# A change to a kernel

A Trainium2 kernel in raw Bass for eight cores. Each change is traced through the code before it is run; then its result is given, and at the end why.

## The inputs

From the reference program:

~~~python
kernel_name = 'mk_sandwich_d1_jaxref_1024_83c07e'
def setup_inputs(seed: int = 0):
    np.random.seed(seed)
    _w = jnp.asarray
    def _L0_attn_setup():
        import jax, jax.numpy as jnp
        import numpy as np
        D_MODEL = 1024
        NUM_HEADS = 16
        WINDOW = 128
        DISP = WINDOW // 2
        SHIFTED = True
        NEG = -9000000000000000.0
        def _create_mask(w):
            m = np.ones((w, w), dtype=np.float32)
            m[:DISP, -DISP:] = 0.0
            m[-DISP:, :DISP] = 0.0
            return jnp.asarray(m)
        key = jax.random.key(seed)
        ks = jax.random.split(key, 5)
        b, s, d = (4, 8192, D_MODEL)
        sc = 1.0 / np.sqrt(d)
        return {'x': jax.random.normal(ks[0], (b, s, d), jnp.float32), 'w_qkv': jax.random.normal(ks[1], (d, 3 * d), jnp.float32) * sc, 'b_qkv': jax.random.normal(ks[2], (3 * d,), jnp.float32) * 0.02, 'w_o': jax.random.normal(ks[3], (d, d), jnp.float32) * sc, 'b_o': jax.random.normal(ks[4], (d,), jnp.float32) * 0.02}
    _L0_attn_in = _L0_attn_setup()
    def _L0_ffn_setup():
        import jax, jax.numpy as jnp
        import numpy as np
        B, S, D = (2, 2048, 1024)
        I = 512
        E = 16
        TOP_K = 2
        def _mlp(x, wg, wu, wd):
            return jnp.einsum('bsi,id->bsd', jax.nn.silu(x @ wg) * (x @ wu), wd)
        key = jax.random.key(seed)
        ks = jax.random.split(key, 10)
        sc_d = 1.0 / np.sqrt(D)
        sc_i = 1.0 / np.sqrt(I)
        return {'x': jax.random.normal(ks[0], (B, S, D), dtype=jnp.float32), 'gate_w': jax.random.normal(ks[1], (D, E), dtype=jnp.float32) * sc_d, 'gate_b': jnp.zeros((E,), dtype=jnp.float32), 'shared_wg': jax.random.normal(ks[2], (D, I), dtype=jnp.float32) * sc_d, 'shared_wu': jax.random.normal(ks[3], (D, I), dtype=jnp.float32) * sc_d, 'shared_wd': jax.random.normal(ks[4], (I, D), dtype=jnp.float32) * sc_i, 'experts_wg': jax.random.normal(ks[5], (E, D, I), dtype=jnp.float32) * sc_d, 'experts_wu': jax.random.normal(ks[6], (E, D, I), dtype=jnp.float32) * sc_d, 'experts_wd': jax.random.normal(ks[7], (E, I, D), dtype=jnp.float32) * sc_i}
    _L0_ffn_in = _L0_ffn_setup()
    _d = {
        "L0_attn_x": _L0_attn_in["x"],
        "L0_attn_w_qkv": _L0_attn_in["w_qkv"],
        "L0_attn_b_qkv": _L0_attn_in["b_qkv"],
        "L0_attn_w_o": _L0_attn_in["w_o"],
        "L0_attn_b_o": _L0_attn_in["b_o"],
        "L0_ffn_gate_w": _L0_ffn_in["gate_w"],
        "L0_ffn_gate_b": _L0_ffn_in["gate_b"],
        "L0_ffn_shared_wg": _L0_ffn_in["shared_wg"],
        "L0_ffn_shared_wu": _L0_ffn_in["shared_wu"],
        "L0_ffn_shared_wd": _L0_ffn_in["shared_wd"],
        "L0_ffn_experts_wg": _L0_ffn_in["experts_wg"],
        "L0_ffn_experts_wu": _L0_ffn_in["experts_wu"],
        "L0_ffn_experts_wd": _L0_ffn_in["experts_wd"],
    }
    _x0 = _d["L0_attn_x"]
    _d["L0_attn_x"] = jax.random.normal(jax.random.fold_in(jax.random.key(seed), 1), (8, 4096, 1024), dtype=_x0.dtype)
    del _x0
    return _d
~~~

## The kernel

This version passes the check below. Parts that the changes do not touch are left out, as marked.

~~~python
from contextlib import ExitStack
import numpy as np
import concourse.bass as bass
import concourse.mybir as mybir
F32 = mybir.dt.float32
HALF = mybir.dt.float16
I32 = mybir.dt.int32
U8 = mybir.dt.uint8
NPHALF = np.float16
AF = mybir.ActivationFunctionType
ALU = mybir.AluOpType
AX = mybir.AxisListType
D = 1024
NE = 16
DI = 512
NQ = 2
ST = 128 * NQ
NSEG = 2 * NQ
NSLOT = 4
NCH = 24
NX = 7
GB = 4
C_REV, C_THR, C_LOW = 0, 16, 48
NCF = 304
NJ = 80
NOH = 6
OB = 4
WBLOCKS = (0, 2, 1, 3, 4, 5)
NWST = 4
SH_SLOT = (NE + 1) % NSLOT
NYB = 5
NXB = 6
NOB = 3
def build(ntok):
    nc = bass.Bass("TRN2", target_bir_lowering=False)
    NT = ntok // 128
    NG = NT // NQ
    NTILE = 2 * NT + NE - 1
    NSTEP = NTILE - NSLOT + 1
    NPT = NT - 2 * NQ
    NSB = 16
    EARLY = [0, 2, 0, 4, 0, 6] + [4 * (gi % 2) for gi in range(6, NSB)]
    NSH = NT
    xh = nc.dram_tensor("x", [ntok, D], F32, kind="ExternalInput")
    wqkv = nc.dram_tensor("wqkv", [6, 128, 8, 512], F32, kind="ExternalInput")
    wo = nc.dram_tensor("wo", [128, 8, D], F32, kind="ExternalInput")
    gatew = nc.dram_tensor("gatew", [D, NE], F32, kind="ExternalInput")
    swg = nc.dram_tensor("swg", [128, 8 * DI], F32, kind="ExternalInput")
    swu = nc.dram_tensor("swu", [128, 8 * DI], F32, kind="ExternalInput")
    swd = nc.dram_tensor("swd", [128, 4 * D], F32, kind="ExternalInput")
    ewg = nc.dram_tensor("ewg", [NE, 128, 8 * DI], F32, kind="ExternalInput")
    ewu = nc.dram_tensor("ewu", [NE, 128, 8 * DI], F32, kind="ExternalInput")
    ewd = nc.dram_tensor("ewd", [NE, 128, 4 * D], F32, kind="ExternalInput")
    bqk = nc.dram_tensor("bqk", [128, 16], F32, kind="ExternalInput")
    bvcol = nc.dram_tensor("bvcol", [128, 8], F32, kind="ExternalInput")
    borow = nc.dram_tensor("borow", [1, D], F32, kind="ExternalInput")
    gbrow = nc.dram_tensor("gbrow", [1, NE], F32, kind="ExternalInput")
    consth = nc.dram_tensor("consth", [128, 512 + ntok // 128], HALF, kind="ExternalInput")
    constf = nc.dram_tensor("constf", [128, NCF], F32, kind="ExternalInput")
    outh = nc.dram_tensor("out", [ntok, D], F32, kind="ExternalOutput")
    x2h = nc.dram_tensor("x2h", [ntok, D], F32)
    z2h = nc.dram_tensor("z2h", [ntok, D], HALF)
    yh = nc.dram_tensor("yh", [NTILE * 128, D], F32)
    scr = nc.dram_tensor("scr", [NE + 1, 128, NCH * 512], HALF)
# ... lines 65 to 68 left out
    def sb(name, shape, dt, stack=ctx):
        return stack.enter_context(nc.sbuf_tensor(name, shape, dt))
    def sem(name):
        return ctx.enter_context(nc.semaphore(name))
# ... lines 73 to 126 left out
    rr = sb("rr", [128, 8], F32, ctx_a)
    glr = sb("glr", [128, 2, GB * NQ, NE], F32, ctx_a)
    gl = sb("gl", [128, GB * NQ, NE], F32, ctx_a)
    ge = sb("ge", [128, GB * NQ, NE], F32, ctx_a)
    m1 = sb("m1", [128, GB * NQ], F32, ctx_a)
    m2 = sb("m2", [128, GB * NQ], F32, ctx_a)
    mi = sb("mi", [128, GB * NQ], F32, ctx_a)
    den = sb("den", [128, GB * NQ], F32, ctx_a)
    cnt = sb("cnt", [128, NT, NE], HALF, ctx_a)
    cum = sb("cum", [128, NT + 1, NE], HALF, ctx_a)
# ... lines 137 to 186 left out
    psa = ctx.enter_context(nc.psum_tensor("PSA", [128, 8, 512], F32))
    PS = psa.ap()
    PSH = psa.ap().bitcast(HALF)
# ... lines 190 to 242 left out
    s_t2 = sem("s_t2")
    s_gl = sem("s_gl")
    s_z2 = sem("s_z2")
    s_yfm = sem("s_yfm")
# ... lines 247 to 256 left out
    s_ptev = sem("s_ptev")
    s_x2 = sem("s_x2")
    s_glb = sem("s_glb")
    s_cnt = sem("s_cnt")
# ... lines 261 to 274 left out
    def kpf(s):
        return s.rearrange("(k p) f -> p k f", p=128)
    def flat(t):
        return t.rearrange("p a b -> p (a b)")
    def rows(dram, t, n):
        return dram[128 * t:128 * (t + n), :].rearrange("(q p) d -> p q d", p=128)
    def n_of(j, ring):
        return j // ring + 1
    def prog_gpsimd(gp):
# ... lines 284 to 293 left out
        def convert(e, lo, src):
            return gp.dma_start(out=scr[e][:, lo:lo + 4096].rearrange("p (a f) -> p a f", f=2048),
                                in_=src.rearrange("p (a f) -> p a f", f=2048))
# ... lines 297 to 299 left out
        for e in range(NE):
            s_conv = s_conv0 if e < NSLOT else s_conv1
            if e == NE - 2:
                gp.wait_ge(s_shw, 16)
            elif e == NE - 1:
                gp.wait_ge(s_w0[0], 16)
            elif e >= 1:
                gp.wait_ge(s_x2, NQ * e)
            convert(e, 0, ewg[e]).then_inc(s_conv, 16)
            convert(e, 4096, ewu[e]).then_inc(s_conv, 16)
# ... lines 310 to 321 left out
        def fetch(t):
            gp.indirect_dma_start(
                out=y1b[:, t % NYB, :], out_offset=None, in_=yh[:, :],
                in_offset=bass.IndirectOffsetOnAxis(ap=posi[:, 0, t:t + 1], axis=0)).then_inc(s_y1[t % NYB], 16)
            gp.indirect_dma_start(
                out=y2b[:, t % NYB, :], out_offset=None, in_=yh[:, :],
                in_offset=bass.IndirectOffsetOnAxis(ap=posi[:, 1, t:t + 1], axis=0)).then_inc(s_y2[t % NYB], 16)
# ... lines 329 to 338 left out
    def prog_sync(sp):
        def load_x(t):
            sp.dma_start(out=xr[:, t % NX, :], in_=xh[128 * t:128 * (t + 1), :]
                         ).then_inc(s_x[t % NX], 16)
        def load_w(b):
            if b >= NWST:
                sp.wait_ge(s_wcd, b - NWST + 1)
                sp.wait_ge(s_wca, b - NWST + 1)
            sp.dma_start(out=wst[:, b % NWST, :, :], in_=wqkv[WBLOCKS[b]]
                         ).then_inc(s_wst[b % NWST], 16)
# ... lines 349 to 365 left out
        def z1_transpose(t):
            g, q = t // NQ, t % NQ
            sp.wait_ge(s_z1, t + 1)
            if g >= 2:
                sp.wait_ge(s_v, 4 * (g - 1))
            else:
                sp.wait_ge(s_wcd, 6)
                sp.wait_ge(s_wca, 6)
            sp.dma_start_transpose(out=z1_fm[g % 2][:, :, 128 * q:128 * q + 128],
                                   in_=z1_tm[:, q, :]).then_inc(s_z1d[q], 16)
        for t in range(NQ, 3 * NQ):
            z1_transpose(t)
        for t in range(NT):
# ... lines 379 to 383 left out
            if t == NT - NQ:
                sp.wait_ge(s_conv0, 16 * 3 * NSLOT)
                sp.dma_start(out=wslot[:, 1, :].bitcast(HALF), in_=scr[0]).then_inc(s_w0[0], 16)
            sp.wait_ge(s_x2, t + 1)
            sp.dma_start(out=x2h[128 * t:128 * (t + 1), :], in_=xr[:, t % NX, :]
                         ).then_inc(s_x2st[t % 4], 16)
# ... lines 390 to 396 left out
            if t + NX < NT:
                sp.wait_ge(s_x2st[t % 4], 16 * n_of(t, 4))
                load_x(t + NX)
            if t % NQ == NQ - 1 and t + 3 * NQ < NT:
                for q in range(NQ):
                    z1_transpose(t + 2 * NQ + 1 + q)
# ... lines 403 to 442 left out
        def load_x2(t):
            sp.dma_start(out=x2b[:, t % NXB, :], in_=x2h[128 * t:128 * (t + 1), :]
                         ).then_inc(s_x2l[t % NXB], 16)
# ... lines 446 to 455 left out
    def prog_tensor(pe):
        def mm8(out, lhs, rhs):
            last = None
            for kc in range(8):
                last = pe.matmul(out, lhs(kc), rhs(kc), start=(kc == 0), stop=(kc == 7))
            return last
        def z1_tr(t):
            pe.wait_ge(s_z1, t + 1)
            if t == 0:
                pe.wait_ge(s_cst, 32)
            else:
                pe.wait_ge(s_z1fm, t)
            for c in range(8):
                last = pe.transpose(PSH[:, 4, 128 * c:128 * c + 128],
                                    z1_tm[:, t % 2, 128 * c:128 * c + 128], ids)
            last.then_inc(s_tr1, 1)
        def qk(g, c):
            if c == 0 and g == 0:
                pe.wait_ge(s_z1fm, NQ)
            elif c == 0:
                for q in range(NQ):
                    pe.wait_ge(s_z1d[q], 16 * g)
            if c >= 2:
                pe.wait_ge(s_qkev, 16 * g + 2 * c - 2)
            elif g >= 1:
                pe.wait_ge(s_vev, 4 * (g - 1) + 3 + c)
            for which in range(2):
                off = 1024 * which + 128 * c
                last = mm8(PS[:, c % 2, ST * which:ST * which + ST],
                           lambda kc: wqkv_sb[:, kc, off:off + 128], lambda kc: z1_fm[g % 2][:, kc, :])
            last.then_inc(s_qk, 1)
        def v_half(g, vi):
            half, q = vi // 2, vi % 2
            if vi < 2:
                pe.wait_ge(s_qkev, 16 * g + 14 + 2 * vi)
            else:
                pe.wait_ge(s_vev, 4 * g + vi - 1)
            mm8(PS[:, vi % 2, :], lambda kc: z1_fm[g % 2][:, kc, 128 * q:128 * q + 128],
                lambda kc: wqkv_sb[:, kc, 2048 + 512 * half:2048 + 512 * half + 512]
                ).then_inc(s_v, 1)
        def scores(g, p):
            pe.wait_ge(s_qkev, 16 * g + 4 * p + 4)
            if 4 * g + p >= 2:
                pe.wait_ge(s_sub, 4 * g + p - 1)
            b = 2 + p % 2
            for ci in range(2):
                c = 2 * p + ci
                for s in range(NSEG):
                    o = ST * ci + 64 * s
                    pe.matmul(PS[0:64, b, o:o + 64],
                              qf[0:64, c, 64 * s:64 * s + 64], kf[0:64, c, 64 * s:64 * s + 64],
                              start=True, stop=True, tile_position=(0, 0))
                    last = pe.matmul(PS[64:128, b, o:o + 64],
                                     qf[64:128, c, 64 * s:64 * s + 64],
                                     kf[64:128, c, 64 * s:64 * s + 64],
                                     start=True, stop=True, tile_position=(64, 64))
            last.then_inc(s_s, 1)
        def p_tr(g, p):
            pe.wait_ge(s_p, 4 * g + p + 1)
            if g == NG - 1 and p == 3:
                pe.wait_ge(s_yfm, 1)
            elif 4 * g + p >= 1:
                pe.wait_ge(s_ptev, 4 * g + p)
            else:
                pe.wait_ge(s_z1fm, NQ)
            for blk in range(4):
                last = pe.transpose(PSH[:, 4, 128 * blk:128 * blk + 128],
                                    psb[:, p % 2, 128 * blk:128 * blk + 128], ids)
            last.then_inc(s_pt, 1)
        def pv(g, p, parity):
            if parity == 0:
                pe.wait_ge(s_ptev, 4 * g + p + 1)
                if p == 0:
                    pe.wait_ge(s_vev, 4 * (g + 1))
                if 4 * g + p >= 1:
                    pe.wait_ge(s_of, 4 * g + p)
            else:
                pe.wait_ge(s_pva, 4 * g + p + 1)
            for ci in range(2):
                c = 2 * p + ci
                for s in range(parity, NSEG, 2):
                    tq = s // 2
                    for hp in range(2):
                        last = pe.matmul(
                            PS[64 * hp:64 * hp + 64, 5, ST * ci + 64 * s:ST * ci + 64 * s + 64],
                            vt[64 * parity:64 * parity + 64, tq,
                               128 * c + 64 * hp:128 * c + 64 * hp + 64],
                            pts[64 * parity:64 * parity + 64, p % 2,
                                ST * ci + 128 * tq + 64 * hp:ST * ci + 128 * tq + 64 * hp + 64],
                            start=True, stop=True, tile_position=(64 * parity, 64 * hp))
            last.then_inc(s_pva if parity == 0 else s_pv, 1)
        def out_proj(t, jh):
            g, q = t // NQ, t % NQ
            bank = 6 if t + 1 < NT else 2
            if jh == 0:
                pe.wait_ge(s_of, 4 * (g + 1))
                if t == 0:
                    pe.wait_ge(s_bob, 1)
                elif t + 1 < NT:
                    pe.wait_ge(s_x2, t)
                else:
                    pe.wait_ge(s_sh, 2)
                if q == 0 and g >= 1:
                    pe.wait_ge(s_gl, g)
            pe.matmul(PS[:, bank + jh, :], esel[:, :], bobs[:, 512 * jh:512 * jh + 512],
                      start=True, stop=False)
            for c in range(8):
                last = pe.matmul(PS[:, bank + jh, :], of[:, c, 128 * q:128 * q + 128],
                                 wo_sb[:, c, 512 * jh:512 * jh + 512], start=False,
                                 stop=(c == 7))
            if jh == 1:
                last.then_inc(s_wo, 1)
        def z2_tr(t):
            pe.wait_ge(s_z2, t + 1)
            g, q = t // NQ, t % NQ
            bank = 4 if t + NQ < NT else 7
            if g + 1 < NG:
                pe.wait_ge(s_ptev, 4 * (g + 1) + 3 + q)
            elif q == 0:
                pe.wait_ge(s_x2, t + 1)
            else:
                pe.wait_ge(s_yfm, t - NPT)
            for c in range(8):
                last = pe.transpose(PSH[:, bank, 128 * c:128 * c + 128],
                                    z2_tm[:, t % 2, 128 * c:128 * c + 128], ids)
            last.then_inc(s_tr2, 1)
        def gate(g):
            if NQ * g < NPT:
                for q in range(NQ):
                    pe.wait_ge(s_z2d[q], 16 * (g + 1))
            else:
                pe.wait_ge(s_yfm, NQ * (g + 1) - NPT)
            pe.wait_ge(s_x2, NQ * (g + 1))
            if g == 0:
                pe.wait_ge(s_gw, 16)
            for q in range(NQ):
                t = NQ * g + q
                last = mm8(PS[:, 6, NE * q:NE * q + NE],
                           lambda kc: z2_fm[:, t // 4, kc, 128 * (t % 4):128 * (t % 4) + 128],
                           lambda kc: gatew_sb[:, kc, :])
            last.then_inc(s_gate, 1)
        z1_tr(0)
        z1_tr(1)
        def have_w(n):
            pe.wait_ge(s_wcd, n)
            pe.wait_ge(s_wca, n)
        have_w(2)
        for c in range(4):
            qk(0, c)
        have_w(4)
        for c in range(4, 8):
            qk(0, c)
        have_w(5)
        v_half(0, 0)
        v_half(0, 1)
        have_w(6)
        v_half(0, 2)
        v_half(0, 3)
        def shared_up(gi, slot, bank, halves=(0, 1)):
            sg, i = gi // 4, gi % 4
            for which in halves:
                base = 8192 * which + 256 * i
                last = mm8(PS[:, bank + which, :],
                           lambda k: wslot[:, slot, base + 1024 * k:base + 1024 * k + 256].bitcast(HALF),
                           lambda k: z2_fm[:, sg, k, :])
            if 1 in halves:
                last.then_inc(s_su, 1)
        def shared_early(gi, halves=(0, 1)):
            if gi == 0:
                pe.wait_ge(s_vev, 4 * NG)
                pe.wait_ge(s_shw, 16)
            elif EARLY[gi] in EARLY[:gi]:
                pe.wait_ge(s_sh, gi - EARLY[gi - 1::-1].index(EARLY[gi]))
            elif EARLY[gi] == 2:
                pe.wait_ge(s_sub, 4 * NG)
            elif EARLY[gi] == 4:
                pe.wait_ge(s_of, 4 * NG)
                pe.wait_ge(s_yfm, NT - NQ - NPT)
            else:
                pe.wait_ge(s_gl, NG)
                pe.wait_ge(s_yfm, NT - NPT)
            shared_up(gi, 0, EARLY[gi], halves)
        for i in range(NG + 1):
            now, nxt, prv = i < NG, i + 1 < NG, i >= 1
            a = NQ * (i - 1)
            if not now:
                break
            if now:
                scores(i, 0)
                scores(i, 1)
            if prv:
                out_proj(a, 0)
                out_proj(a, 1)
            if now:
                p_tr(i, 0)
            if nxt:
                qk(i + 1, 0)
                qk(i + 1, 1)
            if now:
                scores(i, 2)
                pv(i, 0, 0)
            if nxt:
                qk(i + 1, 2)
            if now:
                pv(i, 0, 1)
            if prv:
                out_proj(a + 1, 0)
            if now:
                p_tr(i, 1)
            if prv:
                out_proj(a + 1, 1)
            if i + 1 == NG:
                shared_early(0)
            if now:
                scores(i, 3)
                pv(i, 1, 0)
            if nxt:
                qk(i + 1, 3)
            if now:
                pv(i, 1, 1)
            if nxt:
                qk(i + 1, 4)
            if now:
                p_tr(i, 2)
            if i + 1 == NG:
                shared_early(1)
            if nxt:
                qk(i + 1, 5)
            if now:
                pv(i, 2, 0)
            if i + 1 == NG:
                z2_tr(a)
            if nxt:
                qk(i + 1, 6)
            if now:
                pv(i, 2, 1)
                p_tr(i, 3)
            if nxt:
                qk(i + 1, 7)
            if now:
                pv(i, 3, 0)
            if nxt:
                v_half(i + 1, 0)
            if now:
                pv(i, 3, 1)
            if i + 1 == NG:
                z2_tr(a + 1)
            if nxt:
                v_half(i + 1, 1)
                v_half(i + 1, 2)
                v_half(i + 1, 3)
            if prv:
                gate(i - 1)
            if i == 0:
                pe.wait_ge(s_bvm, 1)
                pe.wait_ge(s_wo_ld, 16)
                for jh in range(2):
                    last = mm8(PS[:, 6 + jh, :], lambda c: bvm[:, c, :],
                               lambda c: wo_sb[:, c, 512 * jh:512 * jh + 512])
                last.then_inc(s_bmm, 1)
        out_proj(NT - 2, 0)
        out_proj(NT - 2, 1)
        out_proj(NT - 1, 0)
        out_proj(NT - 1, 1)
        shared_early(2)
        shared_early(3)
        z2_tr(NT - 2)
        shared_early(4, (0,))
        z2_tr(NT - 1)
        shared_early(4, (1,))
        gate(NG - 1)
        shared_early(5)
        pe.wait_ge(s_cnt, NG // GB + 1)
        pe.matmul(PS[:, 2, :], ustr, flat(cnt[:, :, :]), start=True, stop=False)
        pe.matmul(PS[:, 2, :], ones, flat(cum[:, 0:NT, :]), start=False, stop=True)
        pe.matmul(PS[:, 3, 0:NE], ones, cum[:, NT, :], start=True, stop=True).then_inc(s_rank, 1)
        def token_of_row(n):
            pe.wait_ge(s_oh, n + 1)
            for q in range(OB):
                t = (OB * n + q) % NT
                lhs = oh_row[:, n % NOH, q, :]
                last = pe.matmul(PS[:, 6, 0:NJ], lhs, oh_val[:, n % NOH, q, :],
                                 start=(OB * n + q == 0), stop=(OB * n + q == 2 * NT - 1))
                if t >= 16:
                    last = pe.matmul(PS[:, 7, 0:NJ], lhs, oh_til[:, n % NOH, q, :],
                                     start=(OB * n + q == 16), stop=(OB * n + q == 2 * NT - 1))
            last.then_inc(s_ix, 1)
        for gi in range(6, NSB):
            shared_early(gi)
            if 9 <= gi <= 13:
                for n in range(3 * (gi - 9), 3 * (gi - 8)):
                    token_of_row(n)
            if gi == 13:
                token_of_row(15)
        r_slot = pe.alloc_register("r_slot")
        pe.wait_ge(s_tbl, 1)
        def z_tr(j):
            pe.wait_ge(s_zg[j % 4], 16 * n_of(j, 4))
            if j >= 1:
                pe.wait_ge(s_zfm, j)
            else:
                pe.wait_ge(s_sh, NSB)
            for c in range(8):
                last = pe.transpose(PSH[:, 0, 128 * c:128 * c + 128],
                                    zt[:, j % 4, 128 * c:128 * c + 128], ids)
            last.then_inc(s_zt, 1)
        def weights_of(j):
            pe.reg_load(r_slot, t_slot[0:1, j:j + 1])
            return pe.snap(r_slot, min_val=0, max_val=NSLOT - 1)
        def chunk(v_slot, i):
            ch = wslot[:, bass.ds(v_slot, 1), 1024 * i:1024 * (i + 1)]
            return ch.rearrange("p a f -> p (a f)").bitcast(HALF)
        def address_of(mm):
            return bass.RegisterHandle(mm.ins.ins[0].regref, pe.engine)
        def up_first(j, v_slot):
            pe.wait_ge(s_zfm, j + 1)
            if j < NSLOT:
                for s in range(j + 1):
                    pe.wait_ge(s_w0[s], 16)
            else:
                pe.wait_ge(s_wg[(j - NSLOT) % NSLOT], 16 * n_of(j - NSLOT, NSLOT))
            if j >= 2:
                pe.wait_ge(s_h, j - 1)
            first = None
            for k in range(4):
                for which in range(2):
                    mm = pe.matmul(PS[:, 2 + 2 * (j % 2) + which, :],
                                   zfm[:, j % 2, 128 * k:128 * k + 128],
                                   chunk(v_slot, 8 * which + k), start=(k == 0), stop=False)
                    first = first or address_of(mm)
                    pe.free_register(address_of(mm))
            return first
        def up_second(j, v_slot):
            for k in range(4, 8):
                for which in range(2):
                    mm = pe.matmul(PS[:, 2 + 2 * (j % 2) + which, :],
                                   zfm[:, j % 2, 128 * k:128 * k + 128],
                                   chunk(v_slot, 8 * which + k), start=False, stop=(k == 7))
                    pe.free_register(address_of(mm))
            mm.then_inc(s_up, 1)
        def h_tr(j):
            pe.wait_ge(s_h, j + 1)
            if j >= 1:
                pe.wait_ge(s_hfm, j)
            for i in range(4):
                last = pe.transpose(PSH[:, 1, 128 * i:128 * i + 128],
                                    hb[:, j % 2, 128 * i:128 * i + 128], ids)
            last.then_inc(s_ht, 1)
        def down(j, v_slot):
# ... lines 805 to 809 left out
            if j >= 1:
                pe.wait_ge(s_yd, j)
                pe.wait_ge(s_ya, j)
            else:
                pe.wait_ge(s_idx, 1)
            for half in range(2):
                for i in range(4):
# ... lines 817 to 819 left out
                    pe.free_register(address_of(mm))
                mm.then_inc(s_dn0 if half == 0 else s_dn, 1)
        def forget(v_slot, first):
            n = int(first.name.split("_")[-1])
            pe.free_register(bass.RegisterHandle(f"PE_tmp_{n - 2}", pe.engine))
            pe.free_register(v_slot.val)
# ... lines 826 to 867 left out
    def prog_scalar(act):
        def norm(stage, t, rs, nm, src, dst):
            k = 2 * stage + t % 2
            act.wait_ge(s_var[stage], t + 1)
            act.activation(out=rs, in_=mva[:, k, 1:2], func=AF.Ln, bias=epsc[:, 0:1], scale=1.0)
            act.drain()
            act.activation(out=rs, in_=rs, func=AF.Exp, scale=-0.5)
            act.drain()
            act.activation(out=nm, in_=ngm[:, k:k + 1], func=AF.Identity, bias=0.0, scale=rs)
            act.drain()
            return act.activation(out=dst, in_=src, func=AF.Identity, bias=nm, scale=rs)
        def ln1(t):
            if t >= 2 * NQ:
                act.wait_ge(s_z1d[t % 2], 16 * (t // 2 - 1))
            elif t >= NQ:
                act.wait_ge(s_tr1, t - 1)
            norm(0, t, rsa[:, t % 2:t % 2 + 1], nma[:, t % 2:t % 2 + 1],
                 xr[:, t % NX, :], z1_tm[:, t % 2, :]).then_inc(s_z1, 1)
        def ln2(t):
            bank = 6 if t + 1 < NT else 2
            ps = PS[:, bank:bank + 2, :].rearrange("p a b -> p (a b)")
            norm(1, t, rsa[:, 2 + t % 2:3 + t % 2], nma[:, 2 + t % 2:3 + t % 2], ps, ps
                 ).then_inc(s_t2, 1)
        def ln3(t):
            if t >= 2:
                act.wait_ge(s_z2st[t % 2], 16 * (t // 2))
                if t - 2 < NPT:
                    act.wait_ge(s_z2d[t % 2], 16 * (t // 2))
                else:
                    act.wait_ge(s_tr2, t - 1 - NPT)
            norm(2, t, rstd3[:, t:t + 1], nmr3[:, t:t + 1], xr[:, t % NX, :], z2_tm[:, t % 2, :]
                 ).then_inc(s_z2, 1)
        def copy(out, src):
            return act.activation(out=out, in_=src, func=AF.Identity, bias=0.0, scale=1.0)
        def z1_evac(t):
            act.wait_ge(s_tr1, t + 1)
            copy(z1_fm0[:, :, 128 * (t % 2):128 * (t % 2) + 128],
                 PSH[:, 4, :].rearrange("p (a c) -> p a c", c=128)).then_inc(s_z1fm, 1)
        def z2_evac(t):
            act.wait_ge(s_tr2, t + 1 - NPT)
            copy(z2_fm[:, t // 4, :, 128 * (t % 4):128 * (t % 4) + 128],
                 PSH[:, 4 if t + NQ < NT else 7, :].rearrange("p (a c) -> p a c", c=128)).then_inc(s_yfm, 1)
        def qk_evac(g, c):
            act.wait_ge(s_qk, 8 * g + c + 1)
            if g >= 1:
                act.wait_ge(s_s, 4 * (g - 1) + c // 2 + 1)
            act.activation(out=qf[:, c, :], in_=PS[:, c % 2, 0:ST], func=AF.Identity,
                           bias=bqk8[:, c:c + 1], scale=0.125).then_inc(s_qkev, 1)
            act.activation(out=kf[:, c, :], in_=PS[:, c % 2, ST:2 * ST], func=AF.Identity,
                           bias=bqk_sb[:, 8 + c:9 + c], scale=1.0).then_inc(s_qkev, 1)
        def v_evac(g, vi):
            act.wait_ge(s_v, 4 * g + vi + 1)
            if g >= 1:
                act.wait_ge(s_pv, 4 * g)
            copy(vt[:, vi % 2, 512 * (vi // 2):512 * (vi // 2) + 512], PS[:, vi % 2, :]
                 ).then_inc(s_vev, 1)
        def exps(g, p):
            act.wait_ge(s_sub, 4 * g + p + 1)
            if 4 * g + p >= 2:
                act.wait_ge(s_pt, 4 * g + p - 1)
            act.activation(out=psb[:, p % 2, :], in_=sm[:, p % 2, :],
                           func=AF.Exp).then_inc(s_exp, 1)
        def o_evac(g, p):
            act.wait_ge(s_pv, 4 * g + p + 1)
            if g >= 1:
                act.wait_ge(s_wo, NQ * g)
            copy(of[:, 2 * p:2 * p + 2, :], PS[:, 5, :].rearrange("p (a c) -> p a c", c=ST)
                 ).then_inc(s_of, 1)
        def logits(g):
            n = g // GB
            q0 = NQ * (g % GB)
            act.wait_ge(s_gate, g + 1)
            if n >= 2:
                act.wait_ge(s_glb, n - 1)
            copy(glr[:, n % 2, q0:q0 + NQ, :],
                 PS[:, 6, 0:NQ * NE].rearrange("p (q e) -> p q e", e=NE)).then_inc(s_gl, 1)
        def gate_exp(n, q0=0, q1=GB * NQ):
            act.wait_ge(s_glb, n + 1)
            act.activation(out=ge[:, q0:q1, :], in_=gl[:, q0:q1, :], func=AF.Exp,
                           scale=-1.0).then_inc(s_ge, 1)
        def shared_silu(gi, bank):
            act.wait_ge(s_su, gi + 1)
            if gi >= NSB:
                act.wait_ge(s_sd, 4 * ((gi - NSB) // 4 + 1))
            act.activation(out=hss[:, gi // 4 % 4, gi % 4, :], in_=PS[:, bank, :],
                           func=AF.Silu).then_inc(s_sgs, 1)
        def cast_w(b):
            o = 512 * WBLOCKS[b]
            act.wait_ge(s_wst[b % NWST], 16 * n_of(b, NWST))
            copy(wqkv_sb[:, 4:8, o:o + 512], wst[:, b % NWST, 4:8, :]).then_inc(s_wca, 1)
        act.wait_ge(s_eps, 1)
        ln1(0)
        ln1(1)
        z1_evac(0)
        z1_evac(1)
        cast_w(0)
        cast_w(1)
        act.wait_ge(s_bq8, 1)
        qk_evac(0, 0)
        qk_evac(0, 1)
        cast_w(2)
        qk_evac(0, 2)
        qk_evac(0, 3)
        cast_w(3)
        for c in range(4, 8):
            qk_evac(0, c)
        cast_w(4)
        ln1(2)
        v_evac(0, 0)
        cast_w(5)
        v_evac(0, 1)
        ln1(3)
        v_evac(0, 2)
        v_evac(0, 3)
        for i in range(NG):
            now, nxt, prv = i < NG, i + 1 < NG, i >= 1
            a = NQ * (i - 1)
            if now:
                exps(i, 0)
            if prv:
                ln2(a)
            if nxt:
                qk_evac(i + 1, 0)
            if now:
                exps(i, 1)
            if nxt:
                qk_evac(i + 1, 1)
                qk_evac(i + 1, 2)
            if now:
                o_evac(i, 0)
                exps(i, 2)
            if prv:
                ln3(a)
            if nxt:
                qk_evac(i + 1, 3)
            if now:
                o_evac(i, 1)
            if prv:
                ln2(a + 1)
            if nxt:
                qk_evac(i + 1, 4)
            if now:
                exps(i, 3)
            if nxt:
                qk_evac(i + 1, 5)
            if i + 1 == NG:
                shared_silu(0, EARLY[0])
            if i + 1 == NG:
                z2_evac(a)
            if nxt:
                qk_evac(i + 1, 6)
            if now:
                o_evac(i, 2)
            if prv:
                ln3(a + 1)
            if nxt:
                qk_evac(i + 1, 7)
                v_evac(i + 1, 0)
            if now:
                o_evac(i, 3)
            if i + 1 == NG:
                shared_silu(1, EARLY[1])
            if i + 1 == NG:
                z2_evac(a + 1)
            if i + 2 < NG:
                ln1(a + 6)
            if nxt:
                v_evac(i + 1, 1)
                v_evac(i + 1, 2)
            if i + 2 < NG:
                ln1(a + 7)
            if nxt:
                v_evac(i + 1, 3)
            if prv:
                logits(i - 1)
            if i > GB and i % GB == 1:
                gate_exp(i // GB - 1)
        n = NG // GB - 1
        gate_exp(n, 0, (GB - 1) * NQ)
        ln2(NT - 2)
        ln2(NT - 1)
        shared_silu(2, EARLY[2])
        ln3(NT - 2)
        z2_evac(NT - 2)
        ln3(NT - 1)
        z2_evac(NT - 1)
        logits(NG - 1)
        gate_exp(n + 1, (GB - 1) * NQ, GB * NQ)
        for gi in range(3, 8):
            shared_silu(gi, EARLY[gi])
        def row_values(n):
            t, r = OB * n % NT, n % NOH
            act.wait_ge(s_oht, n + 1)
            if n >= NOH:
                act.wait_ge(s_ix, n - NOH + 1)
            for q in range(OB):
                last = act.activation(out=oh_val[:, r, q, :], in_=oh_til[:, r, q, :],
                                      func=AF.Identity, bias=0.0, scale=valf[:, t + q:t + q + 1])
            last.then_inc(s_oh, 1)
        for n in range(2 * NT // OB):
            if n % 3 == 0 and n < 15:
                shared_silu(8 + n // 3, EARLY[8 + n // 3])
            row_values(n)
        for gi in range(13, NSB):
            shared_silu(gi, EARLY[gi])
        def silu(j):
            act.wait_ge(s_up, j + 1)
            if j >= 2:
                act.wait_ge(s_h, j - 1)
            act.activation(out=gs[:, j % 2, :], in_=PS[:, 2 + 2 * (j % 2), :],
                           func=AF.Silu).then_inc(s_gs, 1)
        silu(0)
        for j in range(NTILE):
            if j + 1 < NTILE:
                silu(j + 1)
            act.wait_ge(s_dn, j + 1)
            if j >= 3:
                act.wait_ge(s_yst[j % 3], 16 * n_of(j - 3, 3))
            act.activation(out=ysb[:, j % 3, 512:1024], in_=PS[:, 7, :], func=AF.Identity,
                           bias=0.0, scale=1.0).then_inc(s_ya, 1)
            act.wait_ge(s_yd, j + 1)
            act.wait_ge(s_ya, j + 1)
            act.dma_start(out=yh[128 * j:128 * (j + 1), :], in_=ysb[:, j % 3, :]
                          ).then_inc(s_yst[j % 3], 16)
        def norm3(t):
            act.wait_ge(s_x2l[t % NXB], 16 * n_of(t, NXB))
            if t == 0:
                act.wait_ge(s_dn, NTILE)
            if t >= NOB:
                act.wait_ge(s_o, t - NOB + 1)
            act.activation(out=acc[:, t % NOB, :], in_=x2b[:, t % NXB, :], func=AF.Identity,
                           bias=nmr3[:, t:t + 1], scale=rstd3[:, t:t + 1]).then_inc(s_z2f, 1)
        def norm4(t):
            rs = rstd4[:, t % 2:t % 2 + 1]
            nm = nmr4[:, t % 2:t % 2 + 1]
            act.wait_ge(s_var[3], t + 1)
            act.activation(out=rs, in_=mv[:, t % 2, 1:2], func=AF.Ln, bias=epsc[:, 0:1], scale=1.0)
            act.drain()
            act.activation(out=rs, in_=rs, func=AF.Exp, scale=-0.5)
            act.drain()
            act.activation(out=nm, in_=nm4[:, t % 2:t % 2 + 1], func=AF.Identity, bias=0.0, scale=rs)
            act.drain()
            if t >= NOB:
                act.wait_ge(s_ost[t % NOB], 16 * n_of(t - NOB, NOB))
            act.activation(out=ob[:, t % NOB, :], in_=acc[:, t % NOB, :], func=AF.Identity,
                           bias=nm, scale=rs).then_inc(s_o, 1)
        norm3(0)
        for t in range(NT):
            if t + 1 < NT:
                norm3(t + 1)
            norm4(t)
            if t % 2 == 0 and 4 <= t < 20:
                shared_silu(NSB + t - 4, 0)
                shared_silu(NSB + t - 3, 2)
    def prog_vector(v):
        def stats(dst, src):
            v.drain()
            v.bn_stats(bnst[:, 0, :], src[:, 0:512])
            v.bn_stats(bnst[:, 1, :], src[:, 512:1024])
            v.drain()
            return v.bn_aggr(dst, flat(bnst.ap()))
        def norm_stats(stage, t, src):
            k = 2 * stage + t % 2
            stats(mva[:, k, :], src)
            v.drain()
            v.tensor_scalar(out=ngm[:, k:k + 1], in0=mva[:, k, 0:1], scalar1=-1.0, scalar2=None,
                            op0=ALU.mult, op1=ALU.bypass).then_inc(s_var[stage], 1)
        def stats1(t):
            if t >= 2:
                v.wait_ge(s_z1, t - 1)
            v.wait_ge(s_x[t % NX], 16 * n_of(t, NX))
            norm_stats(0, t, xr[:, t % NX, :])
        def attn_of(t):
            bank = 6 if t + 1 < NT else 2
            return PS[:, bank:bank + 2, :].rearrange("p a b -> p (a b)")
        def stats2(t):
            v.wait_ge(s_wo, t + 1)
            norm_stats(1, t, attn_of(t))
        def x2_add(t):
            v.wait_ge(s_t2, t + 1)
            x = xr[:, t % NX, :]
            v.tensor_tensor(out=x, in0=attn_of(t), in1=x, op=ALU.add).then_inc(s_x2, 1)
        def stats3(t):
            if t >= 2:
                v.wait_ge(s_z2, t - 1)
            norm_stats(2, t, xr[:, t % NX, :])
        def sub_max(g, p):
            sc = PS[:, 2 + p % 2, :].rearrange("p (s t) -> p s t", t=64)
            v.wait_ge(s_s, 4 * g + p + 1)
            v.tensor_reduce(mx[:, p % 2, :], sc, axis=AX.X, op=ALU.max)
            v.drain()
            if 4 * g + p >= 2:
                v.wait_ge(s_exp, 4 * g + p - 1)
            v.tensor_tensor(out=sm[:, p % 2, :].rearrange("p (s t) -> p s t", t=64), in0=sc,
                            in1=mx[:, p % 2, :].unsqueeze(2).broadcast_to([128, 8, 64]),
                            op=ALU.subtract).then_inc(s_sub, 1)
# ... lines 1164 to 1173 left out
        def pt_evac(g, p):
            v.wait_ge(s_pt, 4 * g + p + 1)
            if 4 * g + p >= 2:
                v.wait_ge(s_pv, 4 * g + p - 1)
            v.tensor_copy(pts[:, p % 2, :], PSH[:, 4, 0:512]).then_inc(s_ptev, 1)
        nt = GB * NQ
        PARTS = [(n, n, 0, nt) for n in range(NG // GB - 1)]
        PARTS += [(NG // GB - 1, NG // GB - 1, 0, nt - NQ), (NG // GB, NG // GB - 1, nt - NQ, nt)]
        def over_q(col):
            return col.unsqueeze(2).broadcast_to([128, col.shape[1], NE])
# ... lines 1184 to 1196 left out
        def gating_bias(part):
            k, n, q0, q1 = PARTS[part]
            v.wait_ge(s_gl, GB * n + q1 // NQ)
            v.drain()
            v.tensor_tensor(out=gl[:, q0:q1, :], in0=glr[:, n % 2, q0:q1, :],
                            in1=gbb[:, :].unsqueeze(1).broadcast_to([128, q1 - q0, NE]),
                            op=ALU.add).then_inc(s_glb, 1)
        def gating_first(part):
            k, n, q0, q1 = PARTS[part]
            o1 = oh1[:, nt * n + q0:nt * n + q1, :]
            l, e = gl[:, q0:q1, :], ge[:, q0:q1, :]
            v.wait_ge(s_ge, k + 1)
            v.tensor_scalar(out=e, in0=e, scalar1=1.0, scalar2=None, op0=ALU.add, op1=ALU.bypass)
            v.drain()
            v.reciprocal(l, e)
            v.drain()
            first_best(o1, m1, q0, q1)
            v.scalar_tensor_tensor(out=l, in0=o1, scalar=-2.0, in1=l, op0=ALU.mult, op1=ALU.add)
            v.drain()
        def gating_second(part):
            k, n, q0, q1 = PARTS[part]
            t0, t1 = nt * n + q0, nt * n + q1
            o1 = oh1[:, t0:t1, :]
            o2 = oh2[:, t0:t1, :]
            d = den[:, q0:q1]
            first_best(o2, m2, q0, q1)
            v.tensor_tensor(out=d, in0=m1[:, q0:q1], in1=m2[:, q0:q1], op=ALU.add)
            v.drain()
            v.reciprocal(d, d)
            v.drain()
            v.tensor_tensor(out=gw1[:, t0:t1], in0=m1[:, q0:q1], in1=d, op=ALU.mult)
            v.tensor_tensor(out=gw2[:, t0:t1], in0=m2[:, q0:q1], in1=d, op=ALU.mult)
            v.tensor_tensor(out=cnt[:, t0:t1, :], in0=o1, in1=o2, op=ALU.add)
            v.drain()
        def gating_count(part):
            k, n, q0, q1 = PARTS[part]
            for t in range(nt * n + q0, nt * n + q1):
                last = v.tensor_tensor(out=cum[:, t + 1, :], in0=cum[:, t, :], in1=cnt[:, t, :],
                                       op=ALU.add)
                v.drain()
            last.then_inc(s_cnt, 1)
        def shared_gate_up(gi, bank):
            h = hss[:, gi // 4 % 4, gi % 4, :]
            v.wait_ge(s_sgs, gi + 1)
            v.tensor_tensor(out=h, in0=h, in1=PS[:, bank, :], op=ALU.mult).then_inc(s_sh, 1)
        def shared_early(gi):
            shared_gate_up(gi, EARLY[gi] + 1)
        def cast_w(b):
            o = 512 * WBLOCKS[b]
            v.wait_ge(s_wst[b % NWST], 16 * n_of(b, NWST))
            v.tensor_copy(wqkv_sb[:, 0:4, o:o + 512], wst[:, b % NWST, 0:4, :]).then_inc(s_wcd, 1)
        stats1(0)
        stats1(1)
        cast_w(0)
        cast_w(1)
        v.wait_ge(s_cst, 32)
        v.tensor_scalar(out=bqk8[:, :], in0=bqk_sb[:, 0:8], scalar1=0.125, scalar2=None,
                        op0=ALU.mult, op1=ALU.bypass).then_inc(s_bq8, 1)
        v.memset(cum[:, 0, :], 0.0)
        cast_w(2)
        cast_w(3)
        stats1(2)
        stats1(3)
        cast_w(4)
        cast_w(5)
        v.wait_ge(s_bias, 80)
        v.tensor_copy(bvm[:, :, :], bvc[:, :].unsqueeze(2).broadcast_to([128, 8, 128])
                      ).then_inc(s_bvm, 1)
        for i in range(NG):
            now, prv = i < NG, i >= 1
            a = NQ * (i - 1)
            if now:
                sub_max(i, 0)
                normalise(i, 0)
            if prv:
                stats2(a)
            if now:
                pt_evac(i, 0)
                sub_max(i, 1)
            if prv:
                x2_add(a)
            if now:
                normalise(i, 1)
                sub_max(i, 2)
                pt_evac(i, 1)
            if prv:
                stats3(a)
            if now:
                normalise(i, 2)
            if prv:
                stats2(a + 1)
            if now:
                pt_evac(i, 2)
                sub_max(i, 3)
            if prv:
                x2_add(a + 1)
            if now:
                normalise(i, 3)
            if i + 1 == NG:
                shared_early(0)
            if prv:
                stats3(a + 1)
            if now:
                pt_evac(i, 3)
            if i + 2 < NG:
                stats1(a + 6)
                stats1(a + 7)
            if i == 0:
                v.wait_ge(s_bmm, 1)
                for r in (0, 32):
                    v.tensor_tensor(out=bobf[r:r + 1, :], in0=bobf[r:r + 1, :],
                                    in1=PS[r:r + 1, 6:8, :].rearrange("p a b -> p (a b)"),
                                    op=ALU.add)
                v.drain()
                v.wait_ge(s_sel, 1)
                v.tensor_copy(bobs[0:1, :], bobf[0:1, :])
                v.tensor_copy(bobs[32:33, :], bobf[32:33, :])
                v.drain()
                v.tensor_tensor(out=bobs[32:33, :], in0=bobf[32:33, :], in1=bobs[32:33, :],
                                op=ALU.subtract).then_inc(s_bob, 1)
            n = (i - 1) // GB - 1
            if n >= 0:
                if i % GB == 1:
                    gating_bias(n)
                elif i % GB == 2:
                    gating_first(n)
                elif i % GB == 3:
                    gating_second(n)
                else:
                    gating_count(n)
        p0, p1 = NG // GB - 1, NG // GB
        shared_early(1)
        gating_bias(p0)
        gating_first(p0)
        stats2(NT - 2)
        stats2(NT - 1)
        x2_add(NT - 2)
        stats3(NT - 2)
        x2_add(NT - 1)
        stats3(NT - 1)
        shared_early(2)
        gating_second(p0)
        gating_count(p0 - 1)
        gating_count(p0)
        gating_bias(p1)
        gating_first(p1)
        gating_second(p1)
        gating_count(p1)
        shared_early(3)
        shared_early(4)
        v.wait_ge(s_rank, 1)
        thr = cf[:, C_THR:C_THR + 32].unsqueeze(1).broadcast_to([128, NE, 32])
        low = cf[:, C_LOW:C_LOW + NE * NE].rearrange("p (a b) -> p a b", b=NE)
        jj = iota[:, 0:NJ].unsqueeze(2).broadcast_to([128, NJ, NE])
        b32 = big[:, 0:NE * 32].rearrange("p (a b) -> p a b", b=32)
        b16 = big[:, 0:NE * NE].rearrange("p (a b) -> p a b", b=NE)
        bj = big[:, :].rearrange("p (a b) -> p a b", b=NE)
        bt = big[:, 0:NT * NE].rearrange("p (a b) -> p a b", b=NE)
        v.tensor_tensor(out=b32, in0=PS[:, 3, 0:NE].unsqueeze(2).broadcast_to([128, NE, 32]),
                        in1=thr, op=ALU.is_gt)
        v.drain()
        v.tensor_reduce(ntl[:, :], b32, axis=AX.X, op=ALU.add)
        v.drain()
        v.tensor_tensor(out=b16, in0=ntl[:, :].unsqueeze(1).broadcast_to([128, NE, NE]), in1=low,
                        op=ALU.mult)
        v.drain()
        v.tensor_reduce(stt_e[:, :], b16, axis=AX.X, op=ALU.add)
        v.drain()
        v.tensor_tensor(out=end_e[:, :], in0=stt_e[:, :], in1=ntl[:, :], op=ALU.add)
        v.tensor_scalar(out=stt_e[:, :], in0=stt_e[:, :], scalar1=128.0, scalar2=None,
                        op0=ALU.mult, op1=ALU.bypass)
        v.drain()
        v.tensor_tensor(out=pos[:, :, :], in0=PS[:, 2, :].rearrange("p (t e) -> p t e", e=NE),
                        in1=stt_e[:, :].unsqueeze(1).broadcast_to([128, NT, NE]), op=ALU.add)
        v.drain()
        shared_early(5)
        for k, oh in enumerate((oh1, oh2)):
            v.tensor_tensor(out=bt, in0=oh[:, :, :], in1=pos[:, :, :], op=ALU.mult)
            v.drain()
            v.tensor_reduce(posf[:, k, :], bt, axis=AX.X, op=ALU.add)
            v.drain()
        v.tensor_copy(posi[:, :, :], posf[:, :, :])
        v.drain()
        v.tensor_scalar(out=til_i[:, :, :], in0=posi[:, :, :], scalar1=7, scalar2=None,
                        op0=ALU.arith_shift_right, op1=ALU.bypass)
        v.tensor_scalar(out=row_i[:, :, :], in0=posi[:, :, :], scalar1=127, scalar2=None,
                        op0=ALU.bitwise_and, op1=ALU.bypass)
        v.drain()
        v.tensor_copy(til_f[:, :, :], til_i[:, :, :])
        v.tensor_copy(row_f[:, :, :], row_i[:, :, :])
        v.drain()
        shared_early(6)
        shared_early(7)
        def one_hot(n):
            k, t, r = OB * n // NT, OB * n % NT, n % NOH
            if n >= NOH:
                v.wait_ge(s_ix, n - NOH + 1)
            v.tensor_tensor(out=oh_til[:, r, :, :],
                            in0=iota[:, 0:NJ].unsqueeze(1).broadcast_to([128, OB, NJ]),
                            in1=til_f[:, k, t:t + OB].unsqueeze(2).broadcast_to([128, OB, NJ]),
                            op=ALU.is_equal)
            v.tensor_tensor(out=oh_row[:, r, :, :],
                            in0=iota.unsqueeze(1).broadcast_to([128, OB, 128]),
                            in1=row_f[:, k, t:t + OB].unsqueeze(2).broadcast_to([128, OB, 128]),
                            op=ALU.is_equal).then_inc(s_oht, 1)
        v.tensor_copy(valf[:, :], val)
        for r in range(2):
            v.wait_ge(s_z2st[r], 16 * (NT // 2))
        for n in range(2 * NT // OB):
# ... lines 1406 to 1422 left out
        v.tensor_scalar(out=ej[:, :], in0=ej[:, :], scalar1=float(NE - 1), scalar2=None,
                        op0=ALU.min, op1=ALU.bypass)
        v.drain()
        v.tensor_scalar(out=ej_i[:, :], in0=ej[:, :], scalar1=1.0, scalar2=None,
# ... lines 1427 to 1434 left out
        v.tensor_scalar(out=t_src[:, :], in0=ej[:, :], scalar1=float(NSLOT),
                        scalar2=float(NE), op0=ALU.add, op1=ALU.min)
        v.drain()
        v.tensor_tensor(out=t_flag[:, 0:NJ - 1], in0=chg[:, 0:NJ - 1], in1=ixf[:, 0:NJ - 1],
                        op=ALU.mult).then_inc(s_tbl, 1)
        shared_early(15)
        def z_evac(j):
            v.wait_ge(s_zt, j + 1)
            if j >= 2:
                v.wait_ge(s_up, j - 1)
            v.tensor_copy(zfm[:, j % 2, :], PSH[:, 0, 0:D]).then_inc(s_zfm, 1)
        def gate_up(j):
            v.wait_ge(s_gs, j + 1)
            if j >= 2:
                v.wait_ge(s_ht, j - 1)
            v.tensor_tensor(out=hb[:, j % 2, :], in0=gs[:, j % 2, :],
                            in1=PS[:, 3 + 2 * (j % 2), :], op=ALU.mult).then_inc(s_h, 1)
        def h_evac(j):
            v.wait_ge(s_ht, j + 1)
            if j >= 2:
                v.wait_ge(s_dn, j - 1)
            v.tensor_copy(hfm[:, j % 2, :], PSH[:, 1, 0:DI]).then_inc(s_hfm, 1)
        def y_evac(j):
            v.wait_ge(s_dn0, j + 1)
            if j >= 3:
                v.wait_ge(s_yst[j % 3], 16 * n_of(j - 3, 3))
            v.tensor_copy(ysb[:, j % 3, 0:512], PS[:, 6, :]).then_inc(s_yd, 1)
# ... lines 1462 to 1471 left out
        for t in range(NT):
# ... lines 1473 to 1489 left out
            v.tensor_scalar(out=nm4[:, t % 2:t % 2 + 1], in0=mv[:, t % 2, 0:1], scalar1=-1.0,
                            scalar2=None, op0=ALU.mult, op1=ALU.bypass).then_inc(s_var[3], 1)
            if t % 2 == 1 and 5 <= t < 21:
                shared_gate_up(NSB + t - 5, 1)
                shared_gate_up(NSB + t - 4, 3)
# ... lines 1495 to 1503 left out
def _permute_wqkv(w_qkv):
    w = np.asarray(w_qkv, np.float32)
    idx = np.zeros(3 * D, np.int64)
    for c in range(8):
        for j in range(128):
            h = 2 * c + (1 if j >= 64 else 0)
            m = j % 64
            idx[128 * c + j] = h * 192 + m
# ... lines 1512 to 1516 left out
def _rows(w):
    w = np.asarray(w, np.float32)
    a, f = w.shape[-2:]
    w = w.reshape(w.shape[:-2] + (a // 128, 128, f))
    return np.ascontiguousarray(np.swapaxes(w, -3, -2))
def _host_layout(b_qkv, b_o, gate_b):
    bqk = np.zeros((128, 16), np.float32)
    b_qkv = np.asarray(b_qkv, np.float32)
    for c in range(8):
        for p in range(128):
            h = 2 * c + (1 if p >= 64 else 0)
            m = p % 64
            bqk[p, c] = b_qkv[h * 192 + m]
# ... lines 1530 to 1572 left out
~~~

## The check

Each version is built for the chip and then run in the instruction-level simulator with its race detector on. The run must end, and the outputs must be finite and agree with the reference within bounds. A version can fail by a data race, a semaphore race, a deadlock, NaN or inf, wrong values, a read of memory that it has not written, or a refusal by the build. The simulator fills memory that was never written with NaN and refuses most reads of bytes that still belong to an earlier tile. The race detector takes semaphore waits and drains, with what follows from them, as order. Queue order serves between TensorE's matmuls and transposes, except in the row-tile case below; on another engine it does not order a compute instruction's write after an earlier compute instruction's read, whatever the distance. It also counts as data races, when nothing orders them, two engines on one PSUM bank and 32-partition quadrant, reads included; two matmuls from different row tiles of one tiling mode into one bank and quadrant; and two Pool instructions in which different Q7 cores both read or both write the same 16 partitions, the cores being counted from each operand's start partition. A wait on an engine's compute instruction covers its earlier compute instructions. Most reads of SBUF or PSUM bytes last written under another tensor's name are refused, padding included.

## Change 1, to the kernel above

~~~diff
--- before.py
+++ after.py
@@ -555,8 +555,8 @@
                     pe.wait_ge(s_x2, t)
                 else:
                     pe.wait_ge(s_sh, 2)
-                if q == 0 and g >= 1:
-                    pe.wait_ge(s_gl, g)
+                if q == 0 and g >= 2:
+                    pe.wait_ge(s_gl, g - 1 if g + 1 < NG else g)
             pe.matmul(PS[:, bank + jh, :], esel[:, :], bobs[:, 512 * jh:512 * jh + 512],
                       start=True, stop=False)
             for c in range(8):
@@ -585,9 +585,11 @@
                     pe.wait_ge(s_z2d[q], 16 * (g + 1))
             else:
                 pe.wait_ge(s_yfm, NQ * (g + 1) - NPT)
-            pe.wait_ge(s_x2, NQ * (g + 1))
+            pe.wait_ge(s_x2, NQ * (g + 2 if g + 2 < NG else g + 1))
             if g == 0:
                 pe.wait_ge(s_gw, 16)
+            else:
+                pe.wait_ge(s_gl, g)
             for q in range(NQ):
                 t = NQ * g + q
                 last = mm8(PS[:, 6, NE * q:NE * q + NE],
@@ -702,9 +704,12 @@
                 z2_tr(a + 1)
             if nxt:
                 v_half(i + 1, 1)
+            if i >= 2:
+                gate(i - 2)
+            if nxt:
                 v_half(i + 1, 2)
                 v_half(i + 1, 3)
-            if prv:
+            if i + 1 == NG:
                 gate(i - 1)
             if i == 0:
                 pe.wait_ge(s_bvm, 1)
@@ -1033,14 +1038,17 @@
                 ln1(a + 6)
             if nxt:
                 v_evac(i + 1, 1)
+            if i >= 2:
+                logits(i - 2)
+            if nxt:
                 v_evac(i + 1, 2)
             if i + 2 < NG:
                 ln1(a + 7)
             if nxt:
                 v_evac(i + 1, 3)
-            if prv:
+            if i + 1 == NG:
                 logits(i - 1)
-            if i > GB and i % GB == 1:
+            if i > GB and i % GB == 2:
                 gate_exp(i // GB - 1)
         n = NG // GB - 1
         gate_exp(n, 0, (GB - 1) * NQ)
@@ -1314,15 +1322,14 @@
                 v.drain()
                 v.tensor_tensor(out=bobs[32:33, :], in0=bobf[32:33, :], in1=bobs[32:33, :],
                                 op=ALU.subtract).then_inc(s_bob, 1)
-            n = (i - 1) // GB - 1
+            n = (i - 2) // GB - 1
             if n >= 0:
-                if i % GB == 1:
+                if i % GB == 2:
                     gating_bias(n)
-                elif i % GB == 2:
                     gating_first(n)
                 elif i % GB == 3:
                     gating_second(n)
-                else:
+                elif i % GB == 0:
                     gating_count(n)
         p0, p1 = NG // GB - 1, NG // GB
         shared_early(1)
~~~

### Trace

1. The diff, hunk by hunk.
   - `out_proj`: the wait `s_gl >= g` for `q == 0, g >= 1` becomes `g >= 2`, with value `g - 1`, or `g` when `g + 1 == NG`. Bank 6.
   - `gate`: the `s_x2` bound becomes `2*(g+2)` when `g + 2 < NG`, else `2*(g+1)`. A wait `s_gl >= g` is added for g ≥ 1.
   - PE loop: `gate(i - 2)` goes between `v_half(i+1, 1)` and `v_half(i+1, 2)`. `gate(i - 1)` remains only at i = NG-1.
   - ACT loop: `logits` moves to match. `gate_exp` moves from i%4 == 1 to i%4 == 2.
   - DVE loop: n becomes `(i-2)//GB - 1`. Bias and first run together at i%4 == 2, second at 3, count at 0.
   No buffer, shape or semaphore is new.

2. Constants. Eight cores share 8×4096 tokens, so ntok = 4096, NT = 32, NG = 16, NPT = 28. The `PS[:, 2, :]` rank matmul of 512 columns (NT*NE = 512) agrees.

3. Are all gates issued, once each? i = 2..15 gives gate(0)..gate(13). i = 15 also gives gate(14). `gate(NG - 1)` after the loop is 15. ACT's `logits` has the same sequence. `s_gate` and `s_gl` thus reach 16 in order.

4. Does gate overwrite attention data in bank 6? `gate(i-2)` at i follows `out_proj(a+1)`, a+1 = 2i-1. Its bound is 2*((i-2)+2) = 2i, which `x2_add(2i-1)` meets.
   - i = 2: gate(0) waits 4, and x2_add(3) is the fourth.
   - i = 8: gate(6) waits 16, x2_add(15).
   - i = 15: gate(13) waits 30, x2_add(29). gate(14) has g+2 = 16, so it waits 2*15 = 30, and out_proj(30) has not been issued yet.
   - gate(15) waits 32, covering out_proj(30).
   `x2_add` follows `ln2` through `s_t2`, so ACT and DVE are both off the bank.

5. Does out_proj overwrite logits not yet copied? Before out_proj(2g) the latest gate is that of iteration g, which is gate(g-2), so `s_gl >= g - 1` is needed.
   - g = 1 (i = 2): no gate issued before, and no wait is needed. The bias product in banks 6 and 7 was covered by `s_bob` at t = 0.
   - g = 2: waits 1, logits(0).
   - g = 14 (i = 15): waits 13, gate(12) from i = 14.
   - g = 15: gates 13 and 14 were both issued in i = 15, and the else arm waits 15.
   Each value is exact. Adjacent gate(13) and gate(14) are separated by `s_gl >= 14`. DVE's next `stats2` waits `s_wo`, so it cannot meet ACT's logits read in bank 6.

6. What did the removed gate(0) at i = 1 carry? It waited `s_x2 >= 2`, and `out_proj(2, 0)` itself waits `s_x2 >= t` = 2. From i = 2 on, the `s_x2` bound at this place is 2i as before. The `s_z2d` wait is one group weaker. On PE the other printed reader of DMA-written `z2_fm` is `shared_up`. Its first use, in i = 15, reads tokens 0..3, covered by gates 0 and 1. gi = 4, 5 read tokens 4..7, and later gi run after gate(15). Closed.

7. Could `s_z2d[q] >= 16*(g+1)` be met early by a later DMA's increments, now that the gate lags? The Trainium skill warns that two DMAs in flight on one semaphore can fill a count. Here `ln3(t)` waits `s_z2d[t%2] >= 16*(t//2)` before rewriting `z2_tm`. The transpose of token t needs `s_z2` (its lines in `prog_sync` are left out), so a successor carries data only after the full earlier count. The guard is unchanged. For gate(13) the value is 224, the fourteenth and last on each q. gate(14) uses `s_yfm >= 2`, met by z2_evac(28) and z2_evac(29), which precede logits on ACT.

8. Can the PE and ACT orders lock? PE: v_half 0, pv(i,3,1), v_half 1, gate(i-2), v_half 2, v_half 3. ACT: v_evac 0, o_evac 3, v_evac 1, logits(i-2), v_evac 2, v_evac 3. v_half(·,2) needs v_evac 0, and v_half(·,3) needs v_evac 1, both before logits. gate needs logits(i-3) from the previous iteration and x2_add(a+1). On DVE that add needs only ln2(a+1) and sub_max(i,3), whose producers stand earlier on PE and ACT. No cycle.

9. Gating schedule on DVE.
   - i = 2..5: n = -1, nothing.
   - i = 6: n = 0, bias(0) and first(0). i = 7: second(0). i = 8: count(0). i = 9: n = 0 but i%4 = 1, nothing.
   - i = 10, 11, 12: n = 1. i = 14: n = 2, bias and first. i = 15: second(2).
   - After the loop: bias(3), first(3), then second(3), count(2), count(3), and part 4.
   Every part runs once and counts stay ascending. bias(0) needs `s_gl >= 4`, logits(3), at i = 5. bias(2) needs 12, logits(11), at i = 13. bias(3) needs 12 + 3 = 15, logits(14), at i = 15.

10. `gating_first` now directly follows `gating_bias`. Can DVE block for ever on `s_ge`? ACT runs `gate_exp(i//4 - 1)` at i = 6, 10, 14 (0, 1, 2), at the iteration's end. To get there ACT needs PE's v_half(i+1, 3), gate(i-2), and ln1(a+7). The latter needs stats1(a+7), which DVE issued before the gating block. At i = 6, ln1(17) needs `s_z1d[1] >= 112`, tokens 3..15. Token 15's transpose is issued by sync at t = 9, after x2_add(9) of i = 5. The other sync lines are partly left out, but DVE has completed all its pre-gating work of i = 6. The block costs time only. After the loop `s_ge` goes to 4 and 5, matching k + 1.

11. Does the adjacency race on `gl` or `ge`? bias writes `gl`, then increments `s_glb`; ACT waits n+1, reads `gl`, writes `ge`, increments `s_ge`; DVE waits before touching `ge`, and before `reciprocal(l, e)` overwrites `gl`. That chain also orders DVE's two `gl` writes. gating_bias starts with `v.drain()` against earlier reads, and `s_glb` orders the next `ge` write after them. `first_best` is left out, but its callers keep the same neighbours inside first and second.

12. `glr` has two slots. logits(8) (i = 10) waits `s_glb >= 1`, bias(0) at i = 6. logits(12) (i = 14) waits 2, bias(1) at i = 10. logits(4..7) write slot 1 while bias(0) reads slot 0. No overwrite and no cycle.

13. Late bank 6 and 7 users. z2_tr(30) uses bank 7 after `s_x2 >= 31`. shared_early(5) writes banks 6 and 7 after `s_gl >= 16`. Both hold. ACT scratch `rsa`/`nma` is still separated by the drains in `norm`.

14. Weighing: no fault was found. The riskiest new access is gate(i-2) writing bank 6 after out_proj(a+1). It is closed by `s_x2 >= NQ*(g+2)`, and its reverse by `s_gl >= g - 1`, with the last-group cases stated exactly. The same-iteration `s_ge` wait is acyclic. The forecast is a pass, with slight doubt from the left-out sync lines.

Verdict before the run: it passes the check (chance of passing: 93 in 100).

### Result

The version passed the check.

## Why change 1 passed

A near version deadlocked:

~~~text
DeadlockException: Deadlock detected!
simulate(): machine quiescent with 5 timeline(s) still parked — deadlock:
  Core 0: PE waits for DVE, DVE waits for ACT, ACT waits for PE.
  Core 0: PE is stuck at I-11853 (EventSemaphore, just before kernel.py:460): s_x2 (Sem212) is 30 and must be >= 32. DVE I-26057 (TensorTensor, kernel.py:1157) would add 1, but comes 37 instructions after I-26020, where DVE is stuck; 1 more instruction would add to it.
[cut]
~~~

From that version to this one:

~~~diff
--- before.py
+++ after.py
@@ -586,5 +586,5 @@
             else:
                 pe.wait_ge(s_yfm, NQ * (g + 1) - NPT)
-            pe.wait_ge(s_x2, min(NQ * (g + 2), NT))
+            pe.wait_ge(s_x2, NQ * (g + 2 if g + 2 < NG else g + 1))
             if g == 0:
                 pe.wait_ge(s_gw, 16)
~~~

The deciding rule comes from the code: a wait may ask only for increments whose own inputs the queues can still supply. Each `gate` up to `gate(13)` is delayed behind a later group's `out_proj` pair in bank 6, so it needs `x2_add` for that pair. In iteration 8, `gate(6)` waits for `s_x2 >= 16`, and `x2_add(15)` supplies it. The tail breaks the pattern. `gate(13)` and `gate(14)` are both issued at i = 15, before `out_proj(30)`. `NQ * (g + 2 if g + 2 < NG else g + 1)` asks 30 of each, which protects bank 6 after `out_proj(29)`.

The near version's `min(NQ * (g + 2), NT)` gives the same 30 for g = 13 but 32 for g = 14. Its message shows PE stuck with `s_x2` at 30 and needing 32. `x2_add(30)` and `x2_add(31)` need PE's later projections, and they also stand behind DVE's gating work. The message does not name the semaphores on which DVE and ACT wait. Likely they are `s_gl >= 15` in `gating_bias(p0)` and `s_gate` in `logits(14)`, which closes the reported PE–DVE–ACT cycle.

The reverse direction, logits overwritten by a projection, is held by `s_gl` at `g - 1`, or `g` for the last group.

On a chip. No chip run of this version is shown, and a pass in the simulator leaves that open.

The trace in hindsight. The forecast was right. Step 4 decided it: it computed 30 for `gate(14)` and noted that `out_proj(30)` had not been issued, which is exactly what the near version violates. Steps 5 and 8 close the reuse of bank 6 and the queue order. Steps 7 and 10 rested partly on left-out `prog_sync` lines, and step 11 on the left-out `first_best`; the pass settles those doubts for the simulator. The other possible block, DVE waiting for ever on `s_ge` inside `gating_first`, did not arise in the passing version, as step 10 argued.

To carry over. When a stage is delayed by one group in a software pipeline and its waits are shifted, evaluate each wait for the last groups against what that queue has already issued, because a cap at the total count can still demand work that comes later on the same queue.
